# A change to a kernel

A Trainium2 kernel in raw Bass. Each change is traced through the code before it is run; then its result is given, and at the end why.

## The inputs

From the reference program:

~~~python
kernel_name = 'mk_flamingo_gated_d1_seqx_r8_8afc83'
~~~

The reference program's inputs, by name, type and shape:

~~~text
x: float32 [32, 56, 128]
ctx_1024: float32 [32, 1500, 128]
g_xattn: float32 [1]
g_ffn: float32 [1]
L0_xattn_Wq: float32 [128, 128]
L0_xattn_bq: float32 [128]
L0_xattn_Wk: float32 [128, 128]
L0_xattn_bk: float32 [128]
L0_xattn_Wv: float32 [128, 128]
L0_xattn_bv: float32 [128]
L0_xattn_Wo: float32 [128, 128]
L0_xattn_bo: float32 [128]
L0_ffn_router_w: float32 [160, 128]
L0_ffn_expert_bias: float32 [160]
L0_ffn_w_gate: float32 [160, 64, 128]
L0_ffn_w_down: float32 [160, 128, 64]
L0_ffn_w_gate_shared: float32 [64, 128]
L0_ffn_w_down_shared: float32 [128, 64]
~~~

## The kernel

This version passes the check below. Parts that the changes do not touch are left out, as marked.

~~~python
import concourse.bass as bass
from concourse import mybir
from contextlib import ExitStack
def flamingo_gated_block(nc, x, ctx, g_xattn, g_ffn, Wq, bq, Wk, bk, Wv, bv, Wo, bo,
                         router_w, expert_bias, w_gate, w_down, w_gate_shared, w_down_shared, out):
    fp32 = mybir.dt.float32
    fp16 = mybir.dt.float16
    ALU = mybir.AluOpType
    ACT = mybir.ActivationFunctionType
    AX = mybir.AxisListType
    B, T, D = x.shape
    C = ctx.shape[1]
    H = 16
    d = D // H
    E, I, _ = w_gate.shape
    TOP_K = 8
    ROUTED_SCALE = 2.5
    EPS_LN = 1e-5
    EPS_TOPK = 1e-9
    QSCALE = float(d) ** -0.5
    N = B * T
    PT = 2 * T
    NP = B // 2
    HT = H * T
    KT = 12
    KP = C // KT
    NCH = 3
    CK = C // NCH
# ... lines 29 to 31 left out
    GC = HT // HG
    VG = 8
    VC = 3 * T
    VW = 3 * d + 1
    OC = 4 * T
    PR = 4
    NTC = 4
    TC = N // NTC
    PPC = NP // NTC
    EP = E // 2
    WPP = EP // (B // 2)
    WR = 4
# ... lines 44 to 47 left out
    EARLY, LATE = (0, 12), (12, NP)
# ... lines 49 to 53 left out
    Q_LO_REST_AT = {(1, 8): (1, 3), (1, 11): (3, 4)}
    SHARED_AT, GATES_AT, CONSTANT_AT, QUERIES_FREE_AT, OUT_FREE_AT = (1, 9), (1, 11), (2, 1), (2, 1), (2, 4)
    AGGR_AT = (B - 2, 2)
    TOKENS_AT = {(B, 1): 0, (B, 4): 1, (B, 7): 2}
# ... lines 58 to 68 stand in the diff
            return stk.enter_context(nc.sbuf_tensor(name, shape, dt))
        def sem(name):
            return stk.enter_context(nc.semaphore(name))
        ident = sb("ident", [128, 128])
# ... lines 73 to 94 left out
        xt = sb("xt", [PT, NP, D])
        xc = sb("xc", [PT, NP, D])
        stat = sb("stat", [PT, 5, NP])
        bst = sb("bst", [PT, NP, 6])
        mv = sb("mv", [PT, NP, 2])
        nst = sb("nst", [PT, 4, EARLY[1]])
        lst = sb("lst", [PT, 4, NP - LATE[0]])
        xnT = sb("xnT", [D, N])
# ... lines 103 to 129 left out
        wsum = sb("wsum", [PT, 3, NP])
        c_scratch = nc.dram_tensor("c_scratch", [EP, 2, N], fp32, kind="Internal").ap()
# ... lines 132 to 137 left out
        sq_rest = e_words[0:PT, 0:(NP - PPC) * D].rearrange("p (n c) -> p n c", c=D)
        sq_first = e_words[0:PT, (NP - PPC) * D:NP * D].rearrange("p (n c) -> p n c", c=D)
        prob = k_words[0:PT, 0:NP * E].rearrange("p (n e) -> p n e", e=E)
        c_words = flat(ctx_in[:, :, :, :], "p a b c -> p (a b c)")
        comb = c_words[0:PT, 0:NP * E].rearrange("p (n e) -> p n e", e=E)
# ... lines 143 to 150 stand in the diff
        x_words = flat(ctx_parts[:, :, :, :, :], "p a b c d -> p (a b c d)")
        w_ahead = [x_words[:, n * 512:(n + 1) * 512].rearrange("p (a c) -> p a c", a=4) for n in range(6)] + \
            [w_out[:, n, :, :] for n in range(AHEAD - 6)]
        t_words = flat(ctT[:, :, :, :, :, :], "p a b c d e -> p (a b c d e)")
        h_hi = t_words[:, 0:N].rearrange("p (a t) -> p a t", a=NTC)
        h_lo = t_words[:, N:2 * N].rearrange("p (a t) -> p a t", a=NTC)
        s_act = t_words[:, 2 * N:2 * N + 4 * TC].bitcast(fp32).rearrange("p (a t) -> p a t", a=2)
        bank = [stk.enter_context(nc.psum_tensor(f"bank{i}", [128, 512], fp32)) for i in range(8)]
        ST = [bank[0], bank[1]]
        SM = [bank[2], bank[3], bank[7]]
        OB = bank[4]
        KB = bank[5]
        VB = bank[6]
        FKB = [KB, SM[2], SM[1]]
        SH = bank[4]
        YB = [bank[0], bank[1], bank[5], bank[4]]
        ZB = [bank[7], bank[2], bank[3], bank[6]]
        TOKB = [KB, KB, KB, OB]
        LGB = [KB, bank[2], bank[3], KB, VB, OB]
        CTB = [bank[2], bank[3], bank[7], bank[5], bank[2], bank[3], OB, VB]
        names = """consts weights_in bias_in small_in late_in x_in x_rest wp_tr wp_cp wp_lo
            ln_sub ln_sq ln_var ln_root rstd_made bn_made mv_made newton xn_made table_loaded ln_done xn_tr xn_cp bqs_made gates_made bv_made
            q_mm q_hi_done q_lo_done q_rows q_rest_rows k_ones ob_cleared wo_rows cv_mm constant_made pre_done sh_tr sh_cp sh_lo o_cleared
# ... lines 174 to 180 stand in the diff
         ln_sub, ln_sq, ln_var, ln_root, rstd_made, bn_made, mv_made, newton, xn_made, table_loaded, ln_done, xn_tr, xn_cp, bqs_made, gates_made, bv_made,
         q_mm, q_hi_done, q_lo_done, q_rows, q_rest_rows, k_ones, ob_cleared, wo_rows, cv_mm, constant_made, pre_done, sh_tr, sh_cp, sh_lo, o_cleared,
# ... lines 183 to 189 stand in the diff
        first_here = [sem(f"first_here{i}") for i in range(NCH)]
        pad_here = sem("pad_here")
        t_here = [sem(f"t_here{i}") for i in range(NCH)]
        kst_here = [sem(f"kst_here{i}") for i in range(2)]
# ... lines 194 to 201 stand in the diff
        NEWTON = 3
        NSMALL = 4
        QROWS = 16 * 3 * HG
        REST_ROWS_AT = {2: (0, 1), 3: (2,)}
# ... lines 206 to 214 left out
        def until(eng, s, value):
            if not isinstance(value, int) or value > 0:
                eng.wait_ge(s, value)
# ... lines 218 to 229 left out
        def aside(step, k, *stages):
            for at, stage in stages:
                if isinstance(step[0], int) and (num(step), k) == at:
                    stage()
        def chunks_at(k, place):
            i = 2 * k + place
            return [i] if i < MT * NCH else []
# ... lines 237 to 250 stand in the diff
            for p0, p1 in ((0, 112), (112, KP)):
                eng.dma_start(dst[p0:p1], src[p0:p1]).then_inc(here, 16)
        def load_x(eng, p0, p1, here):
            for b in range(2):
                eng.dma_start(xt[b * T:(b + 1) * T, p0:p1, :],
                              x.rearrange("(n b) t c -> b t n c", b=2)[b, :, p0:p1, :]).then_inc(here, 16)
# ... lines 257 to 260 left out
        def _(sp):
# ... lines 262 to 270 left out
            def small_inputs():
                sp.dma_start(bo_b[:, :], row(bo).to_broadcast([PT, D])).then_inc(small_in, 16)
                sp.dma_start(eb_b[:, :], row(expert_bias).to_broadcast([PT, E])).then_inc(small_in, 16)
                for n, g in enumerate((g_xattn, g_ffn)):
                    sp.dma_start(g_raw[:, n:n + 1], row(g).to_broadcast([PT, 1])).then_inc(small_in, 16)
                sp.dma_start(sh_raw[0:I, 0, :], w_gate_shared).then_inc(late_in, 16)
                sp.dma_start(sh_raw[:, 1, 0:I], w_down_shared).then_inc(late_in, 16)
                sp.dma_start(r_raw[:, :, :], router_w.rearrange("(a p) h -> p a h", a=2)).then_inc(late_in, 16)
            def stack_queries(c0, c1, parts, here):
                sp.wait_ge(q_hi_done, c1)
                cols = slice(c0 * TC, c1 * TC)
# ... lines 282 to 306 left out
            def output_rows(h0, h1):
                sp.wait_ge(wp_cp, 4)
                sp.wait_ge(o_cleared, 1)
                for h in range(h0, h1):
                    g, c = (h // 3, h % 3) if h < 12 else (h - 12, 3)
                    p0 = 32 * g + (d * c if c < 3 else 0)
# ... lines 313 to 353 left out
                                        4: lambda: output_rows(H // 2, H)})
            def weights_of(n, q, t1=NTC):
                for a in range(2):
                    src = c_scratch[n:n + 1, a, 0:t1 * TC] if isinstance(n, int) else \
# ... lines 358 to 367 stand in the diff
                sp.wait_ge(w_stored[n % WPP], 16 * (n // WPP + 1))
                if n >= 6:
                    sp.wait_ge(w_stored[n - 6], 16 * (B // 2))
                sp.dma_start_transpose(w_ahead[n], w_scratch[n].rearrange("p b c -> p (b c)")).then_inc(w_first, 16)
# ... lines 372 to 382 stand in the diff
                sp.dma_start_transpose(w_ring[:, q, :, :], w_scratch[AHEAD + q].rearrange("p b c -> p (b c)"))\
                  .then_inc(ring_here[q], 16)
# ... lines 385 to 395 stand in the diff
            with sp.Fori(AHEAD // WR + 1, EP // WR) as i:
                for q in range(WR):
                    used = sp.to_reg(i * (WR * NTC) + (q - WR + 2) * NTC)
                    consumed = sp.to_reg(i * (WR * NTC) + (q - WR + 1) * NTC)
                    sp.wait_ge(dn_done, used)
# ... lines 401 to 405 left out
            for c in range(NTC):
                sp.wait_ge(fin_done, c + 1)
                for b in range(2):
                    sp.dma_start(out.rearrange("(n b) t c -> b t n c", b=2)[b, :, c * PPC:(c + 1) * PPC, :],
                                 xc[b * T:(b + 1) * T, c * PPC:(c + 1) * PPC, :]).then_inc(stored, 16)
            sp.wait_ge(stored, 16 * 2 * NTC)
        @block.gpsimd
        def _(pool):
# ... lines 414 to 452 left out
            def expert_pairs(step, pairs):
                h, u = step
                for i in pairs:
# ... lines 456 to 461 left out
                    down = w_in[:, i, 1, :].rearrange("p (e m) -> p e m", e=2)
# ... lines 463 to 503 left out
            def normalise_early(p0, p1):
                pool.wait_ge(mv_made, p1)
                var, root, half, t = (nst[:, i, p0:p1] for i in range(4))
# ... lines 507 to 515 left out
                for p in range(p0, p1):
                    last = pool.tensor_scalar(xc[:, p, :], xt[:, p, :], mv[:, p, 0:1], nst[:, 1, p:p + 1],
# ... lines 518 to 520 left out
            def body(step):
# ... lines 522 to 538 left out
                if on(step, 1):
# ... lines 540 to 542 left out
                    for g in range(HG):
                        last = pool.tensor_tensor(q_st[0:96, u, g, :, :],
                                                  q_stk[0:96, g, bass.ds(b * T, T)].unsqueeze(1).to_broadcast([96, HG, T]),
                                                  stack_mask[:, :].unsqueeze(2).to_broadcast([96, HG, T]), ALU.mult)
                    last.then_inc(qst_made, 1)
# ... lines 548 to 551 left out
            for c in range(TS):
                p = slice(c * PPC, (c + 1) * PPC)
                pool.wait_ge(top_done, 2 * PPC * (c + 1))
                then(pool.tensor_tensor(comb[:, p, :], prob[:, p, :], comb[:, p, :], ALU.subtract))
# ... lines 556 to 567 stand in the diff
                act.wait_ge(ln_sub, n)
                act.activation(sq, xc[:, p0:p1, :], ACT.Square).then_inc(ln_sq, 1)
            def load_root_table(n, at, some):
                act.activation(at, some, ACT.Sqrt).then_inc(table_loaded, 1)
                act.wait_ge(table_loaded, n)
            def root(n, p0, p1):
                act.wait_ge(ln_var, n)
                act.activation(stat[:, 3, p0:p1], stat[:, 2, p0:p1], ACT.Sqrt).then_inc(ln_root, 1)
            def query_tokens(c0, c1):
                for c in range(c0, c1):
                    act.wait_ge(xn_tr, c + 1)
                    act.activation(xnT[:, c * TC:(c + 1) * TC], QB[c][:, 0:TC], ACT.Copy).then_inc(xn_cp, 1)
            def queries(c0, c1):
                for c in range(c0, c1):
                    act.wait_ge(q_mm, c + 1)
                    act.activation(q_hi[:, c * TC:(c + 1) * TC], QB[c][:, 0:TC],
                                   ACT.Identity, bias=bqs[:, 0:1]).then_inc(q_hi_done, 1)
            def first_keys(c):
                act.wait_ge(kp_done, c + 1)
                act.activation(kparts[:, 0, 0, c * CK:(c + 1) * CK], FKB[c][:, 0:CK],
                               ACT.Identity, bias=bkc[:, 0:1]).then_inc(k_hi_done, 1)
            def square_rest():
                act.wait_ge(ln_sub, 2)
                for p in range(*REST):
                    last = act.activation(sq_rest[:, p - PPC, :], xc[:, p, :], ACT.Square, accum_out=stat[:, 0, p:p + 1])
                last.then_inc(ln_sq, 1)
            def scale_rest():
                act.wait_ge(rstd_made, 1)
                for p in range(*REST):
                    last = act.activation(xc[:, p, :], xc[:, p, :], ACT.Copy, scale=stat[:, 4, p:p + 1])
# ... lines 598 to 622 left out
            def gates_and_shared():
# ... lines 624 to 627 left out
                act.activation(sg[:, 0, :], SH[:, 0:I], ACT.Copy).then_inc(sh_cp, 1)
                act.activation(sd[:, 0, :], SH[0:I, I:I + D], ACT.Copy).then_inc(sh_cp, 1)
                act.activation(rT[:, :], SH[:, I + D:I + D + E], ACT.Copy).then_inc(sh_cp, 1)
            def body(step):
                for k in range(KT):
# ... lines 633 to 645 left out
                    aside(step, k, (VAR_REST_AT, lambda: root(2, *REST)), (SCALE_REST_AT, scale_rest),
# ... lines 647 to 649 left out
                          *((at, lambda c=c: tokens(c)) for at, c in TOKENS_AT.items()),
                          (PROB_AT, lambda: sigmoid(1, *EARLY)))
            def tokens(c):
# ... lines 653 to 658 stand in the diff
                act.activation(prob[:, p0:p1, :], prob[:, p0:p1, :], ACT.Sigmoid).then_inc(prob_done, 1)
            def values(bt, c):
                u = bt[1]
                b = num(bt)
                act.wait_ge(vp_done, b * NCH + (c + 1))
                until(act, pv_done, (b - 2) * KT + (c + 1) * TPC)
                src = VB[0:KP, :].rearrange("p (j n) -> p j n", n=D)
# ... lines 666 to 670 left out
            def evacuate(step, k):
                if k < 0 and on(step, 2):
                    b = num(back(step, 2))
                    act.wait_ge(neg_tr, b + 1)
                    if not (isinstance(b, int) and b == 0):
                        hp, up = back(step, 3)
                        act.wait_ge(row_here[up], hp * 16 + 16)
                    act.activation(neg_row[:, :], SM[NSM - 1][0:MT, 0:64].bitcast(fp16), ACT.Copy).then_inc(neg_copied, 1)
                if k >= 0 and on(step, 0):
# ... lines 680 to 682 left out
                    if k % TPC == 2:
                        act.wait_ge(kp_done, b * NCH + (c + 1))
                        if c == 0:
                            until(act, sm_done, (b - 1) * (MT * NCH))
                            if not isinstance(h, int) or h > 0:
                                act.wait_ge(kst_here[u], h * (16 * 3 * HG))
# ... lines 689 to 726 stand in the diff
                        k = (base + q) * NTC + (NTC + t)
                        silu(k, t, k - (NTC - 1))
                        hi_part(k - 1, (t - 1) % NTC, k - NTC)
            pairs(AHEAD)
            with act.Fori(AHEAD // WR + 1, EP // WR) as i:
                pairs(i * WR)
            last = EP * NTC + NTC - 1
            hi_part(last, TS, last - (NTC - 1))
            for c in range(NTC):
                act.wait_ge(dn_done, EP * NTC + (c + 1))
                act.activation(xnT[:, c * TC:(c + 1) * TC], YB[c][:, 0:TC], ACT.Copy).then_inc(y_cp, 1)
        @block.vector
        def _(dve):
            v = nc.vector
            chained = [0]
            def link(ins):
                chained[0] += 1
                ins.then_inc(dve_chain, 1)
                dve.wait_ge(dve_chain, chained[0])
            v.memset(wo_m[:, :, :], 0.0).then_inc(o_cleared, 1)
            v.memset(ones_d[:, :], 1.0).then_inc(o_cleared, 1)
            def centre(p0, p1):
                link(v.reduce_sum(stat[:, 0, p0:p1], xt[:, p0:p1, :], axis=AX.X))
                link(v.tensor_scalar(stat[:, 1, p0:p1], stat[:, 0, p0:p1], -1.0 / D, None, ALU.mult))
                v.tensor_tensor(xc[:, p0:p1, :], xt[:, p0:p1, :],
                                stat[:, 1, p0:p1].unsqueeze(2).to_broadcast([PT, p1 - p0, D]),
                                ALU.add).then_inc(ln_sub, 1)
# ... lines 754 to 758 left out
            def scale(n, p0, p1):
# ... lines 760 to 815 left out
            def body(step):
                for k in range(KT):
# ... lines 818 to 835 left out
                    aside(step, k, (VAR_REST_AT, variance_rest), (RSTD_REST_AT, rstd_rest),
# ... lines 837 to 841 left out
                          *((at, lambda c=c: chosen(c)) for at, c in TOP_AT.items()),
                          *((at, lambda c=c: weights_out(c)) for at, c in COMBT_AT.items()))
                evacuate(step, KT - 1)
            def tokens(c):
                if c == 0:
# ... lines 847 to 853 stand in the diff
                dve.wait_ge(x2_done, h + 1)
                v.bn_stats(bst[:, at, :].rearrange("p a c -> p (a c)"), xt[:, at, :].rearrange("p a c -> p (a c)"))\
                    .then_inc(bn_made, 1)
            def aggregate(p0, p1):
                dve.wait_ge(bn_made, p1)
                for p in range(p0, p1):
                    v.bn_aggr(mv[:, p, :], bst[:, p, :]).then_inc(mv_made, 1)
            def weights_out(c):
                if c == 0:
                    dve.wait_ge(qst_made, B)
                for a in range(2):
                    dve.wait_ge(cb_tr, 2 * c + a + 1)
                    v.tensor_copy(combT[0:EP, a, c * TC:(c + 1) * TC], CTB[2 * c + a][0:EP, 0:TC]).then_inc(cb_cp, 1)
            def biased(groups):
                for q in groups:
# ... lines 869 to 873 left out
                    dve.wait_ge(lg_mm, q + 1)
                    v.tensor_tensor(prob[:, 3 * q:3 * q + n, :],
                                    LGB[q][0:PT, 0:n * E].rearrange("p (n e) -> p n e", e=E),
                                    eb_b[:, :].unsqueeze(1).to_broadcast([PT, n, E]), ALU.add).then_inc(lg_biased, 1)
            def largest(c):
                dve.wait_ge(prob_done, 1 if c < TS else 2)
                if c == 0:
                    dve.wait_ge(split_lo, B * NCH)
                for n in range(c * PPC, (c + 1) * PPC):
                    v.max(top[:, n, :], prob[:, n, :]).then_inc(top_done, 1)
            def replaced(c):
                for i in range(PPC):
                    n = c * PPC + i
                    dve.wait_ge(top_done, 2 * PPC * c + i + 1)
# ... lines 888 to 901 stand in the diff
                    dve.wait_ge(pre_done, 1)
                v.scalar_tensor_tensor(out=xt[:, bass.ds(h, 1), :], in0=VB[0:PT, 0:D].unsqueeze(1),
                                       scalar=tg[:, 0:1], in1=xt[:, bass.ds(h, 1), :],
                                       op0=ALU.mult, op1=ALU.add).then_inc(x2_done, 1)
            def at_end(step):
                return isinstance(step[0], int) and num(step) == B + 2
            def evacuate(step, k):
# ... lines 909 to 913 left out
                if k >= 0 and on(step, 0):
                    h, u = step
                    b = num(step)
                    if k % TPC == 2:
                        dve.wait_ge(k_hi_done, b * NCH + (c + 1))
                        v.scalar_tensor_tensor(out=kparts[:, u, 1, c * CK:(c + 1) * CK],
                                               in0=KB[:, 0:CK], scalar=bkc[:, 0:1],
                                               in1=kparts[:, u, 0, c * CK:(c + 1) * CK],
                                               op0=ALU.add, op1=ALU.subtract).then_inc(k_lo_done, 1)
            def normalise(step):
# ... lines 924 to 927 left out
                v.reciprocal(rec[:, :], VB[:, 0:OC]).then_inc(rec_done, 1)
# ... lines 929 to 931 left out
                v.tensor_tensor(o_nrm[:, :, u, :], rec[:, :].rearrange("p (n t) -> p n t", t=T),
                                o_raw[:, :].rearrange("p (n t) -> p n t", t=T), ALU.mult).then_inc(nrm_done, 1)
            attention(dve, body, B - 2, first=1)
            var, root, half, t_ = (lst[:, i, :] for i in range(4))
            def late_rows():
# ... lines 937 to 940 left out
                link(v.tensor_scalar(var, mv[:, LATE[0]:LATE[1], 1], EPS_LN, None, ALU.add))
                link(v.tensor_scalar(root.bitcast(mybir.dt.int32), var.bitcast(mybir.dt.int32),
                                     -0.5, float(0x5f3759df), ALU.mult, ALU.add))
                link(v.tensor_scalar(half, var, -0.5, None, ALU.mult))
            def newton_step():
# ... lines 946 to 955 stand in the diff
                    dve.wait_ge(top_done, 2 * NP)
                    link(v.tensor_tensor(comb[:, p, :], prob[:, p, :], comb[:, p, :], ALU.subtract))
                else:
                    dve.wait_ge(sums_done, NTC)
                    v.tensor_tensor(comb[:, p, :], comb[:, p, :], wsum[:, 2, p].unsqueeze(2).to_broadcast([PT, PPC, E]),
# ... lines 961 to 1015 stand in the diff
                        k = i * (WR * NTC) + (q * NTC + NTC + t)
                        if t == 0:
                            dve.wait_ge(c_here[q], i * 32)
                        weigh(k, t, k - (NTC - 1), c_ring[q][:, t, :])
                        lo_part(k - 1, (t - 1) % NTC)
# ... lines 1021 to 1024 left out
            for c in range(NTC):
                dve.wait_ge(y_tr, c + 1)
                v.scalar_tensor_tensor(out=xc[:, c * PPC:(c + 1) * PPC, :],
                                       in0=ZB[c][0:PT, :].rearrange("p (n c) -> p n c", c=D),
                                       scalar=tg[:, 1:2], in1=xt[:, c * PPC:(c + 1) * PPC, :],
                                       op0=ALU.mult, op1=ALU.add).then_inc(fin_done, 1)
        @block.tensor
        def _(pe):
# ... lines 1033 to 1036 left out
            def transpose_tokens(c, bank_c):
                for i in range(PPC):
                    last = pe.transpose(bank_c[:, i * PT:(i + 1) * PT], xc[:, c * PPC + i, :], ident[0:PT, 0:PT])
                last.then_inc(xn_tr, 1)
# ... lines 1041 to 1053 left out
            def first_keys(c):
                pe.wait_ge(t_here[c], 16)
                for i, (w, part) in enumerate(((wk_hi, 0), (wk_lo, 0), (wk_hi, 1))):
                    last = pe.matmul(FKB[c][:, 0:CK], w[:, :], ctT[:, 0, c, part, :, 0:KP], start=(i == 0), stop=(i == 2))
# ... lines 1058 to 1063 left out
            def shared_and_router():
# ... lines 1065 to 1067 left out
                for a in range(2):
                    last = pe.transpose(SH[:, I + D + a * (E // 2):I + D + (a + 1) * (E // 2)], r_raw[:, a, :],
# ... lines 1070 to 1084 left out
            def value_product(bt, j):
# ... lines 1086 to 1092 left out
                for g in range(VG):
                    at, w = (0, VC) if g < 4 else (VC, T)
                    src = VC * g if g < 4 else 4 * VC + T * (g - 4)
                    last = pe.matmul(OB[32 * (g % 4):32 * (g % 4) + VW, at:at + w],
# ... lines 1097 to 1099 left out
            def scores(bt, j, f):
# ... lines 1101 to 1106 left out
                for g in (2 * f, 2 * f + 1):
                    last = pe.matmul(ST[f][0:KP, (g % 2) * GC:(g % 2 + 1) * GC],
# ... lines 1109 to 1111 left out
            def maxima(step, i):
# ... lines 1113 to 1123 left out
                rows = q_blk[:, u, :, :].rearrange("p a t -> p (a t)")[:, 128 * m:128 * m + 128]
                pe.matmul(SM[i % NSM][:, 0:CK], rows, kparts[:, u, 0, c * CK:(c + 1) * CK],
                          start=True, stop=True).then_inc(sm_done, 1)
            def body(step):
                for k in range(KT):
# ... lines 1129 to 1141 left out
                    if on(step, 0) and k % TPC == 2:
# ... lines 1143 to 1146 left out
                        for i, (w, part) in enumerate(((wk_hi, 0), (wk_lo, 0), (wk_hi, 1))):
                            last = pe.matmul(KB[:, 0:CK], w[:, :], ctT[:, u, c, part, :, 0:KP], start=(i == 0), stop=(i == 2))
                        last.then_inc(kp_done, 1)
                    if on(step, 1) and k % TPC == 0:
# ... lines 1151 to 1157 left out
                        for i in range(TPC):
                            for n, (part, w) in enumerate(((0, wv_hi), (0, wv_lo), (1, wv_hi))):
                                last = pe.matmul(VB[0:KP, i * D:(i + 1) * D], ctT[:, u, c, part, i, 0:KP],
# ... lines 1161 to 1188 left out
            def output(step):
# ... lines 1190 to 1194 left out
                for n in range(4):
                    last = pe.matmul(VB[0:PT, 0:D], o_nrm[:, n, :, :].rearrange("p a t -> p (a t)"),
                                     wo_m[:, n, :], start=(n == 0), stop=(n == 3))
                last.then_inc(op_done, 1)
            def keep_busy():
                pe.wait_ge(lg_biased, 2)
# ... lines 1201 to 1207 stand in the diff
                    pe.wait_ge(xl_cp, c)
                else:
                    pe.wait_ge(o_copied, B)
                transpose_tokens(c, TOKB[c])
            def logits(groups):
                for q in groups:
                    n = min(3, NP - 3 * q)
                    pe.wait_ge(xf_cp, (3 * q + n - 1) // PPC + 1)
                    if q == 0:
                        pe.wait_ge(xl_cp, 3)
                    elif q == 1:
                        pe.wait_ge(sm_maxed, B * (MT * NCH) - 2)
                    elif q == 2:
                        pe.wait_ge(sm_maxed, B * (MT * NCH) - 1)
                    elif q == 3:
                        pe.wait_ge(lg_biased, 1)
                    elif q == 4:
                        pe.wait_ge(x2_done, NP)
                    elif q == 5:
                        pe.wait_ge(xl_cp, NTC)
                    for i in range(n):
                        last = pe.matmul(LGB[q][0:PT, i * E:(i + 1) * E],
                                         xnT[:, (3 * q + i) * PT:(3 * q + i + 1) * PT], rT[:, :], start=True, stop=True)
                    last.then_inc(lg_mm, 1)
            def weights_out(c):
                pe.wait_ge(comb_done, c + 1)
                if c == 0:
                    pe.wait_ge(lg_biased, 4)
                elif c == 1:
                    pe.wait_ge(neg_copied, B)
                elif c == 2:
                    pe.wait_ge(cb_cp, 2)
                elif c == 3:
                    pe.wait_ge(lg_biased, 6)
                for a in range(2):
                    for i in range(PPC):
                        last = pe.transpose(CTB[2 * c + a][0:EP, i * PT:(i + 1) * PT],
                                            comb[:, c * PPC + i, :].rearrange("p (m a) -> p a m", a=2)[:, a, :],
                                            ident[0:PT, 0:PT])
                    last.then_inc(cb_tr, 1)
# ... lines 1248 to 1250 left out
            hparts = (h_hi, h_lo)
            def shared_up(t):
                for i, (a, b) in enumerate(hilo):
                    last = pe.matmul(ZB[t][0:I, 0:TC], sg[:, a, :], xparts[b][:, t * TC:(t + 1) * TC],
# ... lines 1255 to 1261 stand in the diff
                last.then_inc(z_done, 1)
            def down(k, at, t, w, shared=False, end=False):
                pe.wait_ge(hl_done, k + 1)
                for i, (a, b) in enumerate(hilo):
                    rows = slice(0, I if shared else 128)
                    part = sd[:, a, :] if shared else w[:, 2 + a, :]
                    last = pe.matmul(YB[t][:, 0:TC], part, hparts[b][rows, at, :], start=(shared and i == 0),
                                     stop=(end and i == 2), skip_group_check=True)
                last.then_inc(dn_done, 1)
            pe.wait_ge(xl_cp, TS)
            for t in range(TS):
                pe.wait_ge(cb_cp, 4 + t)
                shared_up(t)
            spread((B // 2 + 1, 0))
            pe.wait_ge(w_first, 16 * AHEAD)
# ... lines 1277 to 1305 stand in the diff
                        k = i * (WR * NTC) + (q * NTC + NTC + t)
                        if first and q == 0:
                            down(k - NTC, t, TS, w_ahead[AHEAD - NTC + t])
                        else:
                            down(k - NTC, t, t, w_ring[:, (q - 1) % WR, :, :])
                        if t == 0:
                            pe.wait_ge(ring_here[q], i * 16 - 16 * (AHEAD // WR - 1))
# ... lines 1313 to 1316 left out
            def finish(c):
                pe.wait_ge(y_cp, c + 1)
                for i in range(PPC):
                    last = pe.transpose(ZB[c][0:PT, i * D:(i + 1) * D],
                                        xnT[:, (c * PPC + i) * PT:(c * PPC + i + 1) * PT], ident[:, :])
                last.then_inc(y_tr, 1)
# ... lines 1323 to 1349 left out
~~~

## The check

Each version is built for the chip and then run in the instruction-level simulator with its race detector on. The run must end, and the outputs must be finite and agree with the reference within bounds. A version can fail by a data race, a semaphore race, a deadlock, NaN or inf, wrong values, a read of memory that it has not written, or a refusal by the build. The simulator fills memory that was never written with NaN and refuses most reads of bytes that still belong to an earlier tile. The race detector takes semaphore waits and drains, with what follows from them, as order. Queue order serves between TensorE's matmuls and transposes, except in the row-tile case below; on another engine it does not order a compute instruction's write after an earlier compute instruction's read, whatever the distance. It also counts as data races, when nothing orders them, two engines on one PSUM bank and 32-partition quadrant, reads included; two matmuls from different row tiles of one tiling mode into one bank and quadrant; and two Pool instructions in which different Q7 cores both read or both write the same 16 partitions, the cores being counted from each operand's start partition. A wait on an engine's compute instruction covers its earlier compute instructions. Most reads of SBUF or PSUM bytes last written under another tensor's name are refused, padding included.

## Change 1, to the kernel above

~~~diff
--- before.py
+++ after.py
@@ -58,11 +58,11 @@
     LOGITS_AT = {(B, 9): (0,), (B, 10): (1,), (B, 11): (2,), (B + 1, 0): (3,)}
     BIASED_AT = {(B, 10): (0,), (B, 11): (1, 2), (B + 1, 0): (3,)}
     PROB_AT, WARM = (B + 1, 0), 12
-    TOP_AT = {(B + 1, 1): 0, (B + 1, 2): 1, (B + 1, 3): 2}
-    COMBT_AT = {(B + 1, 8): 0, (B + 1, 11): 1, (B + 2, 2): 2}
+    TOP_AT = {(B + 1, 1): 0, (B + 1, 3): 1, (B + 1, 4): 2}
+    COMBT_AT = {(B + 1, 5): 0, (B + 1, 8): 1, (B + 1, 11): 2}
     AHEAD, TS = 8, NTC - 1
     TAIL = TS + TS * AHEAD
-    OUT_LATE, TOKENS_LATE, LOGITS_LATE, COMBT_LATE = 5, 12, 15, 24
+    ROWS_LATE, SCALE_LATE, TOKENS_LATE, LOGITS_LATE, PROB_LATE, TOP_LATE, COMBT_LATE = 3, 8, 10, 13, 17, 18, 25
     stk = ExitStack()
     with stk:
         def sb(name, shape, dt=fp32):
@@ -143,8 +143,8 @@
         combT = flat(q_stk[:, :, :], "p a b -> p (a b)", fp32)\
             .rearrange("p (a t) -> p a t", a=2)
         h_words = flat(k_stk[:, :, :, :], "p a b c -> p (a b c)", fp32)
-        h_f = xnT[:, :].rearrange("p (a t) -> p a t", a=NTC)
         v_words = flat(v_sb[:, :, :, :, :], "p a b c e -> p (a b c e)")
+        h_f = v_words[:, 2 * N:3 * N].rearrange("p (a t) -> p a t", a=NTC)
         c_pairs = [words[:, 0:2 * N].rearrange("p (t q c) -> p t q c", t=NTC, q=2) for words in (v_words, h_words)]
         c_ring = [c_pairs[q // 2][:, :, q % 2, :] for q in range(WR)]
         c_last = e_words[:, 0:AHEAD * TC].rearrange("p (n c) -> p n c", c=TC)
@@ -174,7 +174,7 @@
             split_hi split_lo kp_done k_hi_done k_lo_done vp_done v_copied qblk_made qst_made
             sm_done sm_maxed neg_made neg_tr neg_copied st_done exp_done pv_done o_copied rec_done spread_done
             nrm_done op_done x2_done w_hi_done w_lo_done
-            xf_cp xh_cp xl_cp lg_mm lg_biased prob_done top_done sums_done comb_done cb_tr cb_cp c_stored
+            xf_cp xh_cp xl_cp lg_mm lg_biased prob_done top_done sums_done shift_made comb_done cb_tr cb_cp c_stored
             z_done s_done h_done hh_done hl_done dn_done y_cp y_tr fin_done stored dve_chain""".split()
         S = {name: sem(name) for name in names}
         (consts, weights_in, bias_in, small_in, late_in, x_in, x_rest, wp_tr, wp_cp, wp_lo,
@@ -183,7 +183,7 @@
          split_hi, split_lo, kp_done, k_hi_done, k_lo_done, vp_done, v_copied, qblk_made, qst_made,
          sm_done, sm_maxed, neg_made, neg_tr, neg_copied, st_done, exp_done, pv_done, o_copied, rec_done, spread_done,
          nrm_done, op_done, x2_done, w_hi_done, w_lo_done,
-         xf_cp, xh_cp, xl_cp, lg_mm, lg_biased, prob_done, top_done, sums_done, comb_done, cb_tr, cb_cp, c_stored,
+         xf_cp, xh_cp, xl_cp, lg_mm, lg_biased, prob_done, top_done, sums_done, shift_made, comb_done, cb_tr, cb_cp, c_stored,
          z_done, s_done, h_done, hh_done, hl_done, dn_done, y_cp, y_tr, fin_done, stored, dve_chain) = \
             [S[name] for name in names]
         ctx_here = [sem(f"ctx_here{i}") for i in range(2)]
@@ -194,8 +194,9 @@
         row_here = [sem(f"row_here{i}") for i in range(2)]
         w_here = [sem(f"w_here{i}") for i in range(WPP)]
         w_stored = [sem(f"w_stored{i}") for i in range(WPP)]
-        c_first = [sem(f"c_first{t}") for t in range(TS)]
-        c_late, w_first = sem("c_late"), sem("w_first")
+        c_first = [[sem(f"c_first{t}{j}") for j in range(2)] for t in range(TS)]
+        c_late = [sem(f"c_late{j}") for j in range(AHEAD // 2)]
+        w_first = sem("w_first")
         c_here = [sem(f"c_here{i}") for i in range(WR)]
         ring_here = [sem(f"ring_here{i}") for i in range(WR)]
         IDENT, MASKS, K_ONES, V_ONES = 2, 11, 12, 14
@@ -237,14 +238,16 @@
         def tile_at(step, k, late):
             j = k - LAG - late
             return (j, back(step, 2), on(step, 2)) if j >= 0 else (j + KT, back(step, 3), on(step, 3))
-        def earlier(k):
+        def z_free(k):
             if k < TS or k == TAIL:
                 return 0
             return k - TS + 1 if k < TAIL else k - NTC + 1
+        def h_free(k):
+            return k - NTC + 1
         def weighed(k):
             return k - TS + 1 if k < TAIL else k - NTC + 1
-        def place(k):
-            return k % TS if k < TAIL else TS if k == TAIL else k % NTC
+        def z_place(k):
+            return k % TS if k < TAIL else k % NTC
         def row(ap):
             return ap.rearrange("(a n) -> a n", a=1)
         def load_rows(eng, here, dst, src):
@@ -358,10 +361,6 @@
                         c_scratch[bass.ds(n, 1)].rearrange("o a t -> o (a t)")[:, a * N:(a + 1) * N]
                     sp.dma_start(c_ring[q][a::2, 0:t1, :],
                                  src.rearrange("o (t c) -> o t c", c=TC).to_broadcast([I, t1, TC])).then_inc(c_here[q], 16)
-            def store(c):
-                sp.wait_ge(cb_cp, 2 * c + 2)
-                sp.dma_start(c_scratch[:, :, c * TC:(c + 1) * TC], combT[0:EP, :, c * TC:(c + 1) * TC]).then_inc(c_stored, 16)
-                sp.wait_ge(c_stored, 16 * (c + 1))
             for c in range(NCH):
                 sp.wait_ge(t_here[c], 16 * B)
             for n in range(AHEAD):
@@ -372,11 +371,11 @@
             sp.wait_ge(pv_done, (B - 1) * KT)
             sp.wait_ge(st_done, (B - 1) * (2 * KT))
             for t in range(TS):
-                store(t)
+                sp.wait_ge(c_stored, 16 * (t + 1))
                 for j in range(2):
                     for a in range(2):
                         src = c_scratch[2 * j:2 * j + 2, a, t * TC:(t + 1) * TC].unsqueeze(0).to_broadcast([I, 2, TC])
-                        sp.dma_start(c_pairs[j][a::2, t, :, :], src).then_inc(c_first[t], 16)
+                        sp.dma_start(c_pairs[j][a::2, t, :, :], src).then_inc(c_first[t][j], 16)
             for i in range(WPP):
                 sp.wait_ge(w_stored[i], 16 * (B // 2))
             for q in range(WR):
@@ -385,11 +384,12 @@
             for n in range(WR, AHEAD):
                 sp.wait_ge(h_done, TS * (n - WR) + TS)
                 weights_of(n, n % WR, TS)
-            store(TS)
+            sp.wait_ge(c_stored, 16 * NTC)
             sp.wait_ge(pv_done, B * KT)
-            for a in range(2):
-                src = c_scratch[0:AHEAD, a, TS * TC:N].unsqueeze(0).to_broadcast([I, AHEAD, TC])
-                sp.dma_start(c_last[a::2, :, :], src).then_inc(c_late, 16)
+            for j in range(AHEAD // 2):
+                for a in range(2):
+                    src = c_scratch[2 * j:2 * j + 2, a, TS * TC:N].unsqueeze(0).to_broadcast([I, 2, TC])
+                    sp.dma_start(c_last[a::2, 2 * j:2 * j + 2, :], src).then_inc(c_late[j], 16)
             for n in range(AHEAD, AHEAD + WR):
                 sp.wait_ge(h_done, TS * (n - WR) + TS)
                 weights_of(n, n % WR)
@@ -556,12 +556,9 @@
                 pool.wait_ge(sums_done, c + 1)
                 pool.tensor_tensor(comb[:, p, :], comb[:, p, :], wsum[:, 2, p].unsqueeze(2).to_broadcast([PT, PPC, E]),
                                    ALU.mult).then_inc(comb_done, 1)
-            for k in range(TAIL):
-                b = k % TS
-                rows = slice(0, I if k < TS else 128)
-                pool.wait_ge(hh_done, k + 1)
-                until(pool, dn_done, earlier(k))
-                pool.tensor_tensor(h_lo[rows, b, :], h_f[rows, b, :], h_hi[rows, b, :], ALU.subtract).then_inc(hl_done, 1)
+            for c in range(NTC):
+                pool.wait_ge(cb_cp, 2 * c + 2)
+                pool.dma_start(c_scratch[:, :, c * TC:(c + 1) * TC], combT[0:EP, :, c * TC:(c + 1) * TC]).then_inc(c_stored, 16)
         @block.scalar
         def _(act):
             def square(n, sq, p0, p1):
@@ -653,6 +650,8 @@
                 act.wait_ge(xn_tr, NTC + c + 1)
                 if c == 0:
                     act.wait_ge(qblk_made, B)
+                if c == TS:
+                    act.activation(xnT[:, c * TC:(c + 1) * TC], TOKB[c][:, 0:TC], ACT.Copy).then_inc(xf_cp, 1)
                 act.activation(q_hi[:, c * TC:(c + 1) * TC], TOKB[c][:, 0:TC], ACT.Copy).then_inc(xh_cp, 1)
             def sigmoid(n, p0, p1):
                 act.wait_ge(lg_biased, (p1 + 2) // 3)
@@ -689,38 +688,54 @@
                         act.activation(kparts[:, u, 0, c * CK:(c + 1) * CK], KB[:, 0:CK],
                                        ACT.Identity, bias=bkc[:, 0:1]).then_inc(k_hi_done, 1)
             attention(act, body, B, first=1)
-            def silu(k, b, r):
+            def silu(k, z, r):
                 act.wait_ge(z_done, k + 1)
                 until(act, h_done, r - 2)
-                act.activation(s_act[:, (b if isinstance(r, int) is False else r - 1) % 2, :], ZB[b][:, 0:TC], ACT.Silu)\
+                act.activation(s_act[:, (r - 1) % 2 if isinstance(r, int) else z % 2, :], ZB[z][:, 0:TC], ACT.Silu)\
                    .then_inc(s_done, 1)
-            def hi_part(k, b, r, downs=0):
+            def hi_part(k, b, r):
                 act.wait_ge(h_done, r)
-                until(act, dn_done, downs)
+                if isinstance(k, int):
+                    until(act, dn_done, h_free(k))
                 act.activation(h_hi[:, b, :], h_f[:, b, :], ACT.Copy).then_inc(hh_done, 1)
-            def shared(k, b):
+            def shared(k):
+                b = k % NTC
                 act.wait_ge(z_done, k + 1)
-                if k == TAIL:
-                    act.wait_ge(hl_done, earlier(k))
+                until(act, hl_done, h_free(k))
+                until(act, dn_done, h_free(k))
                 act.activation(h_f[0:I, b, :], ZB[b][0:I, 0:TC], ACT.Silu).then_inc(s_done, 1)
                 act.wait_ge(s_done, k + 1)
                 act.activation(h_hi[0:I, b, :], h_f[0:I, b, :], ACT.Copy).then_inc(hh_done, 1)
+            def late_scale():
+                act.wait_ge(shift_made, 1)
+                for p in range(*LATE):
+                    i = p - LATE[0]
+                    last = act.activation(xc[:, p, :], xt[:, p, :], ACT.Identity, scale=lst[:, 1, i:i + 1], bias=lst[:, 2, i:i + 1])
+                last.then_inc(xn_made, 1)
+            def last_weights(c):
+                for a in range(2):
+                    act.wait_ge(cb_tr, 2 * c + a + 1)
+                    act.activation(combT[0:EP, a, c * TC:(c + 1) * TC], CTB[2 * c + a][0:EP, 0:TC], ACT.Copy).then_inc(cb_cp, 1)
             for k in range(TS):
-                shared(k, k)
+                shared(k)
             for k in range(TS, TAIL):
-                silu(k, k % TS, weighed(k))
+                silu(k, z_place(k), weighed(k))
                 if k > TS:
-                    hi_part(k - 1, (k - 1) % TS, weighed(k - 1), earlier(k - 1))
-                if k == TOKENS_LATE + 1:
+                    hi_part(k - 1, (k - 1) % NTC, weighed(k - 1))
+                if k == SCALE_LATE:
+                    late_scale()
+                if k == TOKENS_LATE + 2:
                     tokens(TS)
-                if k == LOGITS_LATE + 3:
+                if k == PROB_LATE:
                     sigmoid(2, *LATE)
-            hi_part(TAIL - 1, TS - 1, weighed(TAIL - 1), earlier(TAIL - 1))
-            shared(TAIL, TS)
+                if k == COMBT_LATE + 1:
+                    last_weights(TS)
+            hi_part(TAIL - 1, (TAIL - 1) % NTC, weighed(TAIL - 1))
+            shared(TAIL)
             for k in range(TAIL + 1, TAIL + 1 + AHEAD):
-                silu(k, place(k), weighed(k))
+                silu(k, z_place(k), weighed(k))
                 if k > TAIL + 1:
-                    hi_part(k - 1, place(k - 1), weighed(k - 1), earlier(k - 1))
+                    hi_part(k - 1, (k - 1) % NTC, weighed(k - 1))
             def pairs(base):
                 for q in range(WR):
                     for t in range(NTC):
@@ -847,7 +862,8 @@
                     dve.wait_ge(q_rest_rows, QROWS)
                 dve.wait_ge(xh_cp, c + 1)
                 cols = slice(c * TC, (c + 1) * TC)
-                v.tensor_copy(xnT[:, cols], TOKB[c][:, 0:TC]).then_inc(xf_cp, 1)
+                if c < TS:
+                    v.tensor_copy(xnT[:, cols], TOKB[c][:, 0:TC]).then_inc(xf_cp, 1)
                 v.tensor_tensor(q_lo[:, cols], TOKB[c][:, 0:TC], q_hi[:, cols], ALU.subtract).then_inc(xl_cp, 1)
             def statistics(h):
                 at = bass.ds(h, 1)
@@ -888,14 +904,14 @@
                     v.match_replace(comb[:, n, :], top[:, n, :], prob[:, n, :], 0.0).then_inc(top_done, 1)
             def sums(c):
                 p = slice(c * PPC, (c + 1) * PPC)
+                dve.wait_ge(top_done, 2 * PPC * c + PPC)
                 link(v.reduce_sum(wsum[:, 0, p], top[:, p, :], axis=AX.X))
-                link(v.tensor_scalar(wsum[:, 1, p], wsum[:, 0, p], EPS_TOPK, None, ALU.add))
-                link(v.reciprocal(wsum[:, 2, p], wsum[:, 1, p]))
-                v.tensor_scalar(wsum[:, 2, p], wsum[:, 2, p], ROUTED_SCALE, None, ALU.mult).then_inc(sums_done, 1)
+                link(v.tensor_scalar(wsum[:, 1, p], wsum[:, 0, p], EPS_TOPK, 1.0 / ROUTED_SCALE, ALU.add, ALU.mult))
+                v.reciprocal(wsum[:, 2, p], wsum[:, 1, p]).then_inc(sums_done, 1)
             def chosen(c):
                 largest(c)
+                sums(c)
                 replaced(c)
-                sums(c)
             def residual(h):
                 dve.wait_ge(op_done, h + 1)
                 if isinstance(h, int) and h == 0:
@@ -946,10 +962,9 @@
                 link(v.tensor_tensor(t_, root, root, ALU.mult))
                 link(v.tensor_tensor(t_, t_, half, ALU.mult))
                 link(v.scalar_tensor_tensor(out=root, in0=t_, scalar=1.5, in1=root, op0=ALU.add, op1=ALU.mult))
-            def late_scale(p0, p1):
-                for p in range(p0, p1):
-                    v.tensor_scalar(xc[:, p, :], xt[:, p, :], mv[:, p, 0:1], lst[:, 1, p - LATE[0]:p - LATE[0] + 1],
-                                    ALU.subtract, ALU.mult).then_inc(xn_made, 1)
+            def late_shift():
+                v.scalar_tensor_tensor(out=half, in0=mv[:, LATE[0]:LATE[1], 0], scalar=-1.0, in1=root,
+                                       op0=ALU.mult, op1=ALU.mult).then_inc(shift_made, 1)
             def late_weights(part):
                 p = slice(*LATE)
                 if part == 0:
@@ -961,55 +976,58 @@
                                     ALU.mult).then_inc(comb_done, 1)
             def weigh(k, b, r, c):
                 dve.wait_ge(s_done, k + 1)
-                dve.wait_ge(hh_done, earlier(k) if isinstance(k, int) else k - (NTC - 1))
                 if isinstance(k, int):
-                    dve.wait_ge(hl_done, earlier(k))
-                v.tensor_tensor(h_f[:, b, :], c, s_act[:, (b if isinstance(r, int) is False else r - 1) % 2, :],
+                    until(dve, hh_done, h_free(k))
+                    until(dve, hl_done, h_free(k))
+                else:
+                    dve.wait_ge(hh_done, k - (NTC - 1))
+                v.tensor_tensor(h_f[:, b, :], c, s_act[:, (r - 1) % 2 if isinstance(r, int) else b % 2, :],
                                 ALU.mult).then_inc(h_done, 1)
             def lo_part(k, b, rows=128):
                 dve.wait_ge(hh_done, k + 1)
                 if isinstance(k, int):
-                    until(dve, dn_done, earlier(k))
-                    if k == TAIL:
-                        dve.wait_ge(hl_done, TAIL)
+                    until(dve, dn_done, h_free(k))
                 v.tensor_tensor(h_lo[0:rows, b, :], h_f[0:rows, b, :], h_hi[0:rows, b, :], ALU.subtract).then_inc(hl_done, 1)
             normalise((B // 2 + 1, 0))
+            for k in range(TS):
+                lo_part(k, k, I)
             for n in range(AHEAD):
                 for t in range(TS):
                     k = TS + TS * n + t
-                    if n == 0:
-                        dve.wait_ge(c_first[t], 16 * 4)
+                    if n < WR and n % 2 == 0:
+                        dve.wait_ge(c_first[t][n // 2], 32)
                     elif n >= WR and t == 0:
                         dve.wait_ge(c_here[n % WR], 32 * (n // WR))
-                    weigh(k, t, weighed(k), c_ring[n % WR][:, t, :])
-                    if k == OUT_LATE:
+                    weigh(k, k % NTC, weighed(k), c_ring[n % WR][:, t, :])
+                    if k > TS:
+                        lo_part(k - 1, (k - 1) % NTC)
+                    if k == ROWS_LATE:
                         late_rows()
-                    if OUT_LATE < k <= OUT_LATE + NEWTON:
+                    if ROWS_LATE < k <= ROWS_LATE + NEWTON:
                         newton_step()
-                    if k == OUT_LATE + NEWTON + 1:
-                        late_scale(LATE[0], LATE[0] + 2)
-                    if k == OUT_LATE + NEWTON + 2:
-                        late_scale(LATE[0] + 2, LATE[1])
-                    if k == TOKENS_LATE + 1:
+                    if k == ROWS_LATE + NEWTON + 1:
+                        late_shift()
+                    if k == TOKENS_LATE + 2:
                         tokens(TS)
                     if k == LOGITS_LATE + 1:
                         biased((4, 5))
-                    if k == LOGITS_LATE + 4:
+                    if k == TOP_LATE:
                         largest(TS)
-                    if k == LOGITS_LATE + 5:
+                    if k == TOP_LATE + 1:
+                        sums(TS)
+                    if k == TOP_LATE + 2:
                         replaced(TS)
-                    if k == LOGITS_LATE + 6:
-                        sums(TS)
-                    if k == LOGITS_LATE + 7:
+                    if k == TOP_LATE + 3:
                         late_weights(0)
-                    if k == LOGITS_LATE + 8:
+                    if k == TOP_LATE + 4:
                         late_weights(1)
-                    if k == COMBT_LATE + 1:
-                        weights_out(TS)
-            dve.wait_ge(c_late, 32)
+            lo_part(TAIL - 1, (TAIL - 1) % NTC)
             for k in range(TAIL + 1, TAIL + 1 + AHEAD):
-                weigh(k, place(k), weighed(k), c_last[:, k - TAIL - 1, :])
-                lo_part(k - 1, place(k - 1), I if k - 1 == TAIL else 128)
+                m = k - TAIL - 1
+                if m % 2 == 0:
+                    dve.wait_ge(c_late[m // 2], 32)
+                weigh(k, k % NTC, weighed(k), c_last[:, m, :])
+                lo_part(k - 1, (k - 1) % NTC, I if k - 1 == TAIL else 128)
             def pairs(i, first=False):
                 for q in range(WR):
                     for t in range(NTC):
@@ -1201,7 +1219,7 @@
                 for _ in range(WARM):
                     pe.matmul(bank[2][0:I, 0:TC], sg[:, 0, :], q_hi[:, 0:TC], start=True, stop=True)
             def tokens(c):
-                pe.wait_ge(xn_made, c + 1 if c < TS else TS + PPC)
+                pe.wait_ge(xn_made, c + 1)
                 if c == 0:
                     pe.wait_ge(k_lo_done, B * NCH)
                 elif c < TS:
@@ -1255,7 +1273,7 @@
                                      start=(i == 0), stop=(i == 2))
                 last.then_inc(z_done, 1)
             def up(k, z, t, w):
-                pe.wait_ge(s_done, earlier(k) if isinstance(k, int) else k - (NTC - 1))
+                pe.wait_ge(s_done, z_free(k) if isinstance(k, int) else k - (NTC - 1))
                 for j, (a, b) in enumerate(hilo):
                     last = pe.matmul(ZB[z][:, 0:TC], w[:, a, :], xparts[b][:, t * TC:(t + 1) * TC],
                                      start=(j == 0), stop=(j == 2))
@@ -1277,29 +1295,32 @@
             for t in range(TS):
                 up(TS + t, t, t, w_ahead[0])
             output((B // 2 + 1, 0))
-            for t in range(TS):
-                down(t, t, t, None, shared=True)
-            for n in range(1, AHEAD):
-                for t in range(TS):
-                    k = TS + TS * n + t
-                    down(k - TS, t, t, w_ahead[n - 1])
-                    up(k, t, t, w_ahead[n])
-                    if k == TOKENS_LATE:
-                        tokens(TS)
-                    if k == LOGITS_LATE:
-                        logits((4, 5))
-                    if k == COMBT_LATE:
-                        weights_out(TS)
+            def down_ahead(k):
+                if k < TS:
+                    down(k, k, k, None, shared=True)
+                elif k < TAIL:
+                    down(k, k % NTC, (k - TS) % TS, w_ahead[(k - TS) // TS])
+                elif k == TAIL:
+                    down(k, TS, TS, None, shared=True)
+                else:
+                    down(k, k % NTC, TS, w_ahead[k - TAIL - 1])
+            for k in range(TS - 1):
+                down_ahead(k)
+            for k in range(2 * TS, TAIL):
+                down_ahead(k - NTC)
+                up(k, z_place(k), (k - TS) % TS, w_ahead[(k - TS) // TS])
+                if k == TOKENS_LATE:
+                    tokens(TS)
+                if k == LOGITS_LATE:
+                    logits((4, 5))
+                if k == COMBT_LATE:
+                    weights_out(TS)
             pe.wait_ge(cb_cp, 2 * NTC)
+            down_ahead(TAIL - NTC)
             shared_up(TS)
             for k in range(TAIL + 1, TAIL + 1 + AHEAD):
-                if k <= TAIL + TS:
-                    down(k - NTC, k - TAIL - 1, k - TAIL - 1, w_ahead[AHEAD - 1])
-                elif k == TAIL + NTC:
-                    down(TAIL, TS, TS, None, shared=True)
-                else:
-                    down(k - NTC, place(k - NTC), TS, w_ahead[k - NTC - TAIL - 1])
-                up(k, place(k), TS, w_ahead[k - TAIL - 1])
+                down_ahead(k - NTC)
+                up(k, z_place(k), TS, w_ahead[k - TAIL - 1])
             def pairs(i, first=False):
                 for q in range(WR):
                     for t in range(NTC):
~~~

### Trace

1. Hunks in order.
 - TOP_AT and COMBT_AT move. The late constants are split up.
 - h_f moves from `xnT` to `v_words[:, 2*N:3*N]`.
 - A new semaphore `shift_made` appears. `c_first` becomes [t][j] and `c_late` becomes [j].
 - `earlier`/`place` become `z_free`/`h_free`/`z_place`.
 - SP loses `store`, and its c_late DMAs become pairs.
 - Pool loses its h_lo loop and gains four `c_scratch` stores on `c_stored`.
 - ACT takes xf_cp for chunk 3, late_scale and last_weights.
 - DVE gets sums with one fewer instruction, late_shift, and all the lo_parts.
 - PE gets a new xn_made count, and `down` now lags `up` by four.

2. Sizes. `ZB[c][0:PT,:]` rearranged with c=D filling 512 words gives PPC*D = 512. With EARLY ending at 12 and TS = 3 this fits PPC = 4, NP = 16, B = 32, D = 128. TAIL = 3 + 24 = 27.

3. New home of h_f. Can it overwrite V values still in use? The first writer is ACT in `shared(0)`, after `act.wait_ge(z_done, k + 1)`. The PV matmuls of the last batch come before `shared_up` on TensorE, and a wait on an engine's compute instruction covers its earlier compute instructions. DVE writes follow `s_done`, hence the same point. c_pairs[0] stops at 2*N, so c and h_f are disjoint. The length of v_sb is in left-out lines, so its bound cannot be formed here.

4. Late layer norm. late_shift computes (mean * -1) * root into `half` at k = 7, after the three newton steps at 4, 5, 6. ACT at k = 8 computes root*xt + shift, which equals (xt - mean)*root. The operands are per-partition [PT,1] scalars, legal on ACT. xn_made was 3 early increments plus 4; now it is 3 + 1, which meets `c + 1` = 4.

5. Chunk 3 tokens. ACT reads OB twice, then increments xh_cp. DVE waits for xh_cp at 4 before its own read of OB, so the two readers are apart. Logits q = 4 needs (14)//4+1 = 4 xf_cp and q = 5 the same: 3 from DVE and 1 from ACT. The wait for 3 on PE (q = 3) precedes z_done, so the ACT increment is ordered after it.

6. sums. (s + eps) * (1/2.5), then the reciprocal, gives 2.5/(s + eps), as before. The new wait at c = 0 is 4, at c = 1 it is 12, at c = 3 it is 28, and each equals the count after `largest(c)`. Pool waits for both top_done 8(c+1) and sums_done c+1, so the swapped order is harmless.

7. Rings in the ahead phase. h slots are k%4.
 - weigh(7) rewrites slot 3 after hh_done 4 and hl_done 4.
 - hi_part(7) waits dn_done 4, and lo_part(7) likewise.
 - PE issues down 0, 1 first, then at k = 6 down 2 and up 6, and at k = 7 down 3.
 - down(3) needs hl 4, from lo_part(3) in DVE's trip 4, which needs hh 4 from ACT's trip 4, whose silu(4) needs z_done 5. That was issued before.
 - At k = 27, down_ahead(23) and then shared_up(3) into bank 6. ACT `shared(27)` waits hl 24 and dn 24, both reachable.
 - At k = 35, down(31); hi_part(35) needs dn 32.
 No cycle shows.

8. Late cross waits. PE tokens at k = 10 needs ACT's trip 8 and so z_done 9, already issued. PE logits at 13 needs DVE's and ACT's trip 12. Sigmoid at 17 needs lg_biased 6 from trip 14. PE transposes at 25 need comb_done 4 from trip 22. ACT copies at 26 need z_done 27, issued after the transposes. YB[3] and ZB[3] come after `pe.wait_ge(cb_cp, 2 * NTC)`. All progress.

9. Moved COMBT slots. c = 2 reuses banks 2 and 3 after cb_cp 2. shared_up waits cb_cp 4, 5, 6 before banks 7, 2, 3, matching CTB[2], CTB[4], CTB[5]. Whether pool's body ends early enough for (B + 1, 5) lies in left-out lines.

10. Removed SP store. Waits that went with it: cb_cp 2c+2 (now on pool) and `sp.wait_ge(c_stored, 16 * (c + 1))` before the next store was issued. Issue and wait used to be on one engine, so at most one store was in flight on c_stored.

11. New pool stores: `pool.wait_ge(cb_cp, 2 * c + 2)` and then `pool.dma_start(...).then_inc(c_stored, 16)` for c = 0..3. Can stores 0 and 1 be in flight together? Pool does not wait for c_stored. Store 1 needs only cb_cp 4, which DVE raises in weights_out(1) after cb_tr 4, PE's comb_done 2 and neg_copied B. None of the printed waits on that path depends on c_stored or on c_first. Store 2 needs cb_cp 6, in the same state.

12. SP meanwhile does `sp.wait_ge(c_stored, 16 * (t + 1))`. At t = 0 the value 16 may be made of parts from store 0's engines and store 1's. The Trainium skill's DMA page says each engine posts its own +1, that DMAs are not ordered even through the same queue, and that two in-flight DMAs sharing a semaphore can pass a wait early. Nothing orders store 0's completion before store 1's increments. The waits for 16 and 32 can be met by different increments. At 48 all three are in, since store 3 needs cb_cp 8, which follows weighs that need c_first[2]. So store 3 is separated and the fault is confined to stores 0 to 2.

13. Does slot distance close it? The stores become ready three k slots apart, but spacing in time is not a semaphore order, and the check takes only waits and drains. A consequence would be SP reading c_scratch columns of chunk 0 before they land.

14. Others: c_first[t][j] receives two DMAs and is waited for its total, 32. c_late[j] is the same: total 32. These split semaphores are sound. Weigh for n = 1 and 3 is covered by the waits at n = 0 and 2.

15. Weighing. Values, rings and banks trace clean. The one fault found is the shared c_stored, with stores unordered against SP's partial waits on every schedule as far as order is concerned. It would be met first as a semaphore race, with a data race on c_scratch only behind it. The forecast is a semaphore-race report on c_stored.

Verdict before the run: it fails with a semaphore race (chance of passing: 22 in 100).

### Result

The version failed with a semaphore race.

~~~text
SemaphoreRace: SP (I-482) waits for semaphore $178 c_stored >= 16, which can be met by Pool (I-1297) (incremented it to 16) and also by Pool (I-1299) (incremented it to 32): on hardware the wait may pass after either.
~~~

## Trying a fix

Step 12 found it: SP (I-482) is the `c_stored` wait for 16, Pool I-1297 is store 0 and I-1299 store 1. Holding store 1 until store 0's 16 has arrived would cure it; a Pool wait supplies that for every store without further semaphores.

~~~diff
--- before.py
+++ after.py
@@ -559,4 +559,5 @@
             for c in range(NTC):
                 pool.wait_ge(cb_cp, 2 * c + 2)
+                until(pool, c_stored, 16 * c)
                 pool.dma_start(c_scratch[:, :, c * TC:(c + 1) * TC], combT[0:EP, :, c * TC:(c + 1) * TC]).then_inc(c_stored, 16)
         @block.scalar
~~~

Pool now waits for 16, 32 and 48 before stores 1, 2 and 3, so each later increment is ordered after the increments that SP's wait counted. These waits depend only on stores already issued, so they add no cycle, and no count changes. The split `c_first` and `c_late` totals stay at 32. The remaining risk is a second fault hidden by the first, in the moved rings or in left-out lines. Chance of passing: 83 in 100.

The patched version passed the check.

The run confirms that completing each Pool store before issuing the next clears the race report; the patched version was not run on a chip. The patch cures the fault. It gives up overlap among the Pool stores, which the original kernel did not have either. The wait for 48 before store 3 adds no needed order, by step 12. One semaphore per store, awaited at 16 by SP, would also serve and keep overlap.

## Why change 1 failed

The deciding rule comes from the message and from the Trainium skill's DMA page: the 16 completion counts of a DMA arrive separately, so two DMAs in flight on one semaphore can fill a wait for the first. Before the change, SP's own wait for `16 * (c + 1)` after each store kept at most one in flight. A chip could be harmed: SP's broadcast load could read chunk 0 of `c_scratch` before all of store 0 has landed. That harm was not run.

The trace in hindsight. The forecast was right, and steps 10 to 12 decided it. Step 13 rightly refused spacing in k as order.

Steps 3 and 9 rested on left-out lines, for the length of `v_sb` and for where Pool's body ends. The patched version keeps both arrangements and clears the check, which settles them for the checker only. It likewise settles the ring and deadlock traces of steps 7 and 8. The trace named one possible consequence, a data race on `c_scratch`; the check reported none in the patched version, where each store completes before the next is issued.

To carry over. When DMA stores move to another engine than the one that waits for them, check whether the old wait also kept them one at a time; if several can now be in flight on one semaphore, a wait for part of their total races with an increment that is ordered neither after that wait nor after the increments that it counts.
